# A change to a kernel

A Trainium2 kernel in raw Bass. Each change is traced through the code before it is run; then its result is given, and at the end why.

## The inputs

From the reference program:

~~~python
kernel_name = 'mk_adj_preln_d4_adj_512_2d96b9'
~~~

The reference program's inputs, by name, type and shape:

~~~text
x: float32 [3327, 512]
adj: int32 [3327, 3327]
L0_gnn_W_self: float32 [512, 512]
L0_gnn_b_self: float32 [512]
L0_gnn_W_nb: float32 [512, 512]
L0_gnn_b_nb: float32 [512]
L0_gnn_W_comb: float32 [1024, 512]
L0_gnn_b_comb: float32 [512]
L1_gnn_W: float32 [8, 512, 64]
L1_gnn_a: float32 [8, 128]
L2_gnn_W: float32 [4, 128, 128]
L2_gnn_a: float32 [4, 256]
L3_gnn_W: float32 [512, 512]
L3_gnn_a1: float32 [512]
L3_gnn_a2: float32 [512]
~~~

## The kernel

This version passes the check below. Parts that the changes do not touch are left out, as marked.

~~~python
import concourse.bass as bass
from concourse import mybir
from contextlib import ExitStack
N, D, P = 3327, 512, 128
NT = 26
NEG = -9000000000000000.0
HEADS = [1, 8, 4, 1]
FP32 = mybir.dt.float32
I32 = mybir.dt.int32
ALU = mybir.AluOpType
ACT = mybir.ActivationFunctionType
AX = mybir.AxisListType
class Turns:
    def __init__(self, nc, ctx, name):
        self.sems = {(e, n): ctx.enter_context(nc.semaphore(f"{name}_{e}{n}")) for e in ENGINES for n in (1, 16)}
        self.items = []
        self.last = None
    def turn(self, engine, fn, amount=1):
        item = {"engine": engine, "fn": fn, "amount": amount, "wait": None, "to": None}
        if self.last is not None:
            n = self.last["amount"]
            self.last["to"] = item["wait"] = self.sems[engine, n]
        self.items.append(item)
        self.last = item
    def dma(self, fn):
        self.turn("sync", fn, 16)
    def loop(self, count, body):
# ... lines 28 to 36 left out
        after = {"engine": "sync", "fn": None, "amount": 1, "wait": None, "to": None}
# ... lines 38 to 49 left out
                e.wait_ge(item["wait"], 16 if item["wait"] is self.sems[name, 16] else 1)
                e.sem_clear(item["wait"])
# ... lines 52 to 57 left out
ENGINES = ["sync", "tensor", "vector", "scalar", "gpsimd"]
def rsqrt_steps(y, var, hv, t, wide=False):
    guess = float(0x5F3759DF - (1 << 30) - (1 << 22))
    yield lambda e: e.tensor_scalar(hv, var, 1e-5, -0.5, ALU.add, ALU.mult)
    yield lambda e: e.tensor_scalar(y.bitcast(I32), hv.bitcast(I32), -0.5, guess, ALU.mult, ALU.add)
    for _ in range(3):
        if wide:
            yield lambda e: e.tensor_tensor(t, y, y, ALU.mult)
            yield lambda e: e.tensor_tensor(t, t, hv, ALU.mult)
            yield lambda e: e.scalar_tensor_tensor(y, t, 1.5, y, ALU.add, ALU.mult)
        else:
            yield lambda e: e.tensor_scalar(t, hv, y, y, ALU.mult, ALU.mult)
            yield lambda e: e.tensor_scalar(y, t, 1.5, y, ALU.add, ALU.mult)
def chain_dense(T, nc, g, dr):
    f = g["f"]
    ident, ps, ps2, ps3 = g["ident"], g["ps"], g["ps2"], g["ps3"]
    WE = g["WE"]
    hT = f(0, 4 * N).rearrange("p (k n) -> p k n", n=N)
    WH = f(13312, 26 * D).rearrange("p (t o) -> p t o", o=D)
    base = 13312 * 2
    DB, U = f(base, N), f(base + 3328, N)
    ADJ = f(base + 6656, N).bitcast(I32)
    V = f(base + 9984, N)
    PT = f(base + 13312, NT * P).rearrange("p (t i) -> p t i", i=P)
# ... lines 82 to 85 left out
    XT, YT, VT, H, HT, BI = (f(b2 + D * k, D) for k in range(6))
    W = f(b2 + 3328, 4 * D).rearrange("p (k o) -> p k o", k=4)
    W2 = f(b2 + 3328 + 4 * D, 4 * D).rearrange("p (k o) -> p k o", k=4)
    st = g["small"]
    WDB = f(x0, 4 * P).rearrange("p (k i) -> p k i", i=P)
    def at(e, i):
        return bass.ds(nc.s_assert_within(i * P - ((i + 7) >> 5), 0, N - P, skip_runtime_bounds_check_because="i < 26"), P)
# ... lines 93 to 108 left out
    for l in range(4):
        NH, F = HEADS[l], D // HEADS[l]
        T.dma(lambda e, i, l=l: e.dma_start(W.rearrange("p k o -> p (k o)"), dr["PW"][0 if l == 0 else l + 1]))
# ... lines 112 to 124 left out
            def tr(e, i):
                for k in range(4):
                    last = e.transpose(ps[:, k * P:(k + 1) * P], H[:, k * P:(k + 1) * P], ident)
                return last
# ... lines 129 to 132 left out
            def product(w, n, to):
                def mm(e, i):
                    for k in range(4):
                        last = e.matmul(ps[:, 0:n], HT[:, k * P:(k + 1) * P], w(k), start=k == 0, stop=k == 3)
                    return last
                T.turn("tensor", mm)
# ... lines 139 to 160 left out
                    def db(e, i, j=j, n=n):
                        for k in range(4):
                            last = e.matmul(ps[:, 0:n], WDB[:, k, :], hT[:, k, j:j + n], start=k == 0, stop=k == 3)
                        return last
# ... lines 165 to 189 left out
                    def tr(e, i, js=js, c=c):
                        for j, n in js:
                            last = e.transpose(ps[0:n, (j - c) * P:(j - c + 1) * P], U[:, j * P:j * P + n], ident)
                        return last
# ... lines 194 to 200 left out
                def mm(e, i):
                    for j in range(NT):
                        n = min(P, N - j * P)
                        last = e.matmul(ps2[:, 0:F], PT[0:n, j, :], WH[0:n, j, h * F:(h + 1) * F],
                                        start=j == 0, stop=j == NT - 1)
                    return last
# ... lines 207 to 212 left out
FP16 = mybir.dt.float16
U8 = mybir.dt.uint8
U32 = mybir.dt.uint32
NC = 5
NK = 16
SEG = 416
NSEG = 8
HALF = 256
ROW = 2 * HALF + 8
WIDE = 2 * HALF + 16
FAR = 4096.0
class Queues:
    def __init__(self, nc, ctx):
        self.nc, self.ctx = nc, ctx
        self.sem = {e: ctx.enter_context(nc.semaphore(f"q_{e}")) for e in ENGINES[1:]}
        self.count = dict.fromkeys(self.sem, 0)
        self.slots = {}
        self.marks = {}
        self.items = {e: [] for e in ENGINES}
    def op(self, engine, fn, key=None):
        if key is not None:
            self.count[engine] += 1
            assert key not in self.marks, key
            self.marks[key] = (self.sem[engine], self.count[engine])
        self.items[engine].append((fn, self.sem[engine] if key is not None else None, 1))
    def dma(self, engine, fn, slot, key):
        if slot not in self.slots:
            self.slots[slot] = [self.ctx.enter_context(self.nc.semaphore(f"d_{slot}")), 0]
        s = self.slots[slot]
        s[1] += 16
        self.marks[key] = (s[0], s[1])
        self.items[engine].append((fn, s[0], 16))
    def wait(self, engine, *keys):
        for key in keys:
            self.items[engine].append((None, key, 0))
    def emit(self, e, name):
        met = {}
        for fn, x, n in self.items[name]:
            if fn is None:
                sem, value = self.marks[x]
                if met.get(id(sem), 0) < value:
                    met[id(sem)] = value
                    e.wait_ge(sem, value)
            else:
                last = fn(e)
                if x is not None:
                    last.then_inc(x, n)
class Thread:
    def __init__(self, a=0.0, b=1.0):
        self.a, self.b = a, b
        self.ops = []
    def __call__(self, fn, *after, key=None, dep=True):
        self.ops.append((fn, after, key, dep))
def merged(Q, *threads):
    threads = [t for t in threads if t.ops]
    at = sorted((t.a + (t.b - t.a) * (n + 0.5) / len(t.ops), k, n) for k, t in enumerate(threads) for n in range(len(t.ops)))
    if Q.count["vector"]:
        Q.wait("vector", merged.last)
    last = {}
    for _, k, n in at:
        fn, after, key, dep = threads[k].ops[n]
        if dep and n:
            Q.wait("vector", last[k])
        Q.wait("vector", *after)
        last[k] = ("v", Q.count["vector"])
        Q.op("vector", fn, last[k])
        if key is not None:
            Q.marks[key] = Q.marks[last[k]]
        merged.last = last[k]
def sparse(Q, nc, g, dr):
    f, psum = g["f"], g["psum"]
    ident, WE = g["ident"], g["WE"]
    V, S, T, G, SP = "vector", "scalar", "tensor", "gpsimd", "sync"
    HALFROW = NSEG * SEG // 2
    NG = 4
    at = [0]
    def take(n, shape=None, dt=None):
        v = f(at[0], n)
        at[0] += n
        if dt is not None:
            v = v.bitcast(dt)
        return v if shape is None else v.rearrange(shape[0], **shape[1])
    X = take(NT * D, ("p (t o) -> p t o", dict(o=D)))
    SbW, STbW = take(NT * 160), take(NT * 160)
    Sb, STb = (v.bitcast(U8).rearrange("p (t e) -> p t e", t=NT) for v in (SbW, STbW))
    K1 = take(NT * 20, ("p (t c k) -> p t c k", dict(c=NC, k=NK)), U8)
    WLF = [take(4 * WIDE) for _ in range(2)]
    W0 = [w[:, 0:4 * D].rearrange("p (k o) -> p k o", k=4) for w in WLF]
    WL = [w.rearrange("p (k a o) -> p k a o", k=4, a=2) for w in WLF]
    IDX = take(NT * 6, ("p (t c) -> p t c", dict(c=6)), U32)
    SM = take(2 * NT * 16, ("p (a t h) -> p a t h", dict(a=2, h=16)))
    R = take(NT * 18, ("p (t c) -> p t c", dict(c=18)))
    NEGM = take(NT * NK, ("p (t k) -> p t k", dict(k=NK)))
    DEG, END, FL, RDEG, HS = take(NT), take(NT), take(NT), take(NT), take(4 * NT, ("p (k t) -> p k t", dict(k=4)))
    UPPER = take(P)
    I128, K16, EC, ROWID = take(P), take(NK), take(NC), take(1)
    hsum, mrow = take(4), take(ROW)
    small = [take(20) for _ in range(2)]
    fl = take(4)
    H = take(D)
    HT = [take(D, ("p (k i) -> p k i", dict(k=4))) for _ in range(2)]
    WO = [take(WIDE) for _ in range(2)]
    shared = at[0]
    ADJ = [take(N + 1) for _ in range(2)]
    S1, S2 = (take(4 * D, ("p (k o) -> p k o", dict(k=4))) for _ in range(2))
    PA, PB = (v[:, NT * 160 - 4 * D:].rearrange("p (k o) -> p k o", k=4) for v in (SbW, STbW))
    FREE = (NT * 160 - 4 * D) // 160
    AB = WO[1][:, 0:D]
    IO = take(HALFROW // 2, None, FP16)
    MARK = [take(HALFROW, None, FP16) for _ in range(2)]
    CAND, CAND2 = take(64), take(64)
    VO = take(D)
    tmp16 = take(NK)
    kk, colf, z5 = take(NC), take(NC), take(NC)
    tmp80 = take(NC * NK, ("p (c k) -> p c k", dict(c=NC)))
    E640, A640, STF = take(640), take(320, None, FP16), take(640)
    ST6, MV = take(NT * 6, ("p (t c) -> p t c", dict(c=6))), take(NT * 2, ("p (t c) -> p t c", dict(c=2)))
    RS, NM, HV, TT = take(NT), take(NT), take(NT), take(NT)
    assert at[0] <= g["arena_words"], at[0]
    at[0] = shared
    GB = [take(NC * WIDE, ("p (c o) -> p c o", dict(c=NC))) for _ in range(NG)]
    ST32 = take(640)
    SEL = [g["sel"][:, k, :] for k in range(3)] + [take(640)]
    DK = take(NC * NK * 8)
    EM = take(NK * 8)
    U5 = take(NC * 8, ("p (c h) -> p c h", dict(c=NC)))
    Y = take(D)
    VT = [take(D) for _ in range(2)]
    Y2 = VT[0]
    rden, u8 = take(8), take(8)
    assert at[0] <= g["arena_words"], at[0]
    p_q, p_ell, p_t, p_small = psum[:, 0, 0:80], psum[:, 0, 128:256], psum[:, 1, :], psum[:, 4, :]
    p_prep, p_bias = [psum[:, 5, :], psum[:, 6, :]], psum[:, 7, :]
    p_list, p_own = psum[:, 0, 0:NC * 18], [psum[:, 2, :], psum[:, 3, :]]
    p_num = [psum[:, 2:4, :], psum[:, 4:6, :]]
    p_wh = psum[:, 6:8, 0:HALF + 8]
    def rows(t):
        return min(P, N - t * P)
    def parts(t):
        return [(0, P)] if t < NT - 1 else [(0, 112), (112, rows(t))]
    def pool(fn, key, *after):
        if pool.last:
            Q.wait(G, pool.last)
        Q.wait(G, *after)
        Q.op(G, fn, key)
        pool.last = key
    pool.last = None
    def iota(out, pattern, base, mult, key):
        pool(lambda e: e.iota(out, pattern=pattern, base=base, channel_multiplier=mult,
                              allow_small_or_imprecise_dtypes=True), key)
    def pieces(engine, dst, src, t, slot, key):
        keys = []
        for q, (a, b) in enumerate(parts(t)):
            Q.dma(engine, lambda e, a=a, b=b: e.dma_start(dst(a, b), src(a, b)), f"{slot}_{q}", (*key, q))
            keys.append((*key, q))
        return keys
    def done(key, t):
        return [(*key, q) for q in range(len(parts(t)))]
    def load_adj(t):
        if t >= 2:
            Q.wait(SP, ("mark", t - 2))
        if t == NT - 1:
            Q.wait(SP, "adjpad")
        buf = ADJ[t % 2].bitcast(I32)
        pieces(SP, lambda a, b: buf[a:b, 0:N], lambda a, b: dr["adj"][t * P + a:t * P + b, :], t, f"adj{t % 2}", ("adj", t))
    def weights(l, key):
        slot, which = (l + 1) % 2, l + 1
        Q.wait(SP, ("pwout", which), *([("pwout", 0), ("pwout", 1)] if l < 3 else []))
        src = dr["PW"][which].rearrange("p (k a o) -> p k a o", k=4, a=2)
        for a in range(2):
            Q.dma(SP, lambda e, a=a: e.dma_start(WL[slot][:, :, a, 0:HALF], src[:, :, a, :]), f"wl{slot}{a}", (*key, a))
    def natural(x):
        return x.rearrange("(k p) o -> p k o", p=P)
    def prep_load(fn, slot, key, *after, engine=G):
        Q.wait(engine, *after)
        Q.dma(engine, fn, slot, key)
    def prep_loads(which):
        w, b = (("W_nb", "b_nb"), ("W_self", "b_self"))[which]
        half = D * (1 - which)
        engine = G if which else SP
        prep_load(lambda e: e.dma_start(PA, natural(dr[w])), f"pa{which}", ("pal", which), *([("ptr", 0, 3)] if which else []), engine=engine)
        prep_load(lambda e: e.dma_start(PB, natural(dr["W_comb"][half:half + D, :])), f"pb{which}", ("pbl", which),
                  *([("pbias", 0)] if which else []), engine=engine)
        prep_load(lambda e: e.dma_start(g["bcol"], dr[b].rearrange("(k p) -> p k", p=P), allow_slow_non_contiguous=True),
                  f"pbc{which}", ("pbc", which), *([("pbias", 0)] if which else []), engine=engine)
# ... lines 398 to 416 left out
    pool(lambda e: e.memset(WEall, 0.0), "we0")
    Q.dma(SP, lambda e: e.dma_start(g["brow"][0:1, 1, :], dr["b_comb"].rearrange("(a n) -> a n", a=1)), "bcomb", "bcomb")
    load_adj(0)
    prep_loads(0)
    load_adj(1)
    Q.dma(SP, lambda e: e.dma_start(X[:, 0:13, :], dr["x"][0:13 * P, :].rearrange("(t p) o -> p t o", p=P)), "xa", "xa")
    Q.wait(SP, "mrow0")
    Q.dma(SP, lambda e: e.dma_start(dr["T"][0][N:N + 1, :], mrow[0:1, 0:D]), "zero", "zero")
    def late_loads():
        Q.dma(SP, lambda e: e.dma_start(X[:, 13:25, :], dr["x"][13 * P:25 * P, :].rearrange("(t p) o -> p t o", p=P)), "xb", "xb")
        Q.wait(SP, "xpad")
        pieces(SP, lambda a, b: X[a:b, NT - 1, :], lambda a, b: dr["x"][(NT - 1) * P + a:(NT - 1) * P + b, :], NT - 1, "xc", ("xc",))
    def first_norm(t0, t1, key, *after):
        v = Thread()
        for t in range(t0, t1):
            v(lambda e, t=t: e.bn_stats(ST6[:, t, :], X[:, t, :]), *(after if t == t0 else []), dep=False)
        for t in range(t0, t1):
            v(lambda e, t=t: e.bn_aggr(MV[:, t, :], ST6[:, t, :]), dep=t == t0)
        for fn in rsqrt_steps(RS[:, t0:t1], MV[:, t0:t1, 1], HV[:, t0:t1], TT[:, t0:t1], True):
            v(fn)
        v(lambda e: e.scalar_tensor_tensor(NM[:, t0:t1], MV[:, t0:t1, 0], -1.0, RS[:, t0:t1], ALU.mult, ALU.mult), key=key)
        return v
    def prep_bank(key, fn, after, out):
        bank = p_prep[len(prep_bank.keys) % 2]
        if len(prep_bank.keys) >= 2:
            Q.wait(T, prep_bank.keys[-2])
        Q.wait(T, *after)
        for c in range(4):
            Q.op(T, lambda e, c=c: fn(e, bank, c), key if c == 3 else None)
        Q.wait(S, key, *out[2])
        Q.op(S, lambda e: e.activation(out[1], bank, ACT.Copy), out[0])
        prep_bank.keys.append(out[0])
    prep_bank.keys = []
    def prep_transposed(name, src, dst, loaded, free):
        for k in range(4):
            prep_bank(("ptr", name, k),
                      lambda e, bank, c, k=k: e.transpose(bank[:, c * P:(c + 1) * P], src[:, c, k * P:(k + 1) * P], ident),
                      [loaded, "ident"], (("pc", name, k), dst[:, k, :], free))
    def prep_product(which, k):
        prep_bank(("pm", which, k),
                  lambda e, bank, c: e.matmul(bank, S1[:, c, k * P:(k + 1) * P], PB[:, c, :], start=c == 0, stop=c == 3),
                  [("pc", which, 3), ("pbl", which)], (("pw", which, k), W0[which][:, k, :], []))
        if k == 3:
            Q.marks["w", 10 * which] = Q.marks["pw", which, 3]
    def prep_bias(which):
        Q.wait(T, ("pbc", which), ("pbl", which))
        for c in range(4):
            Q.op(T, lambda e, c=c: e.matmul(p_bias[0:1, :], g["bcol"][:, c:c + 1], PB[:, c, :], start=which == 0 and c == 0,
                                            stop=False), ("pbias", which) if c == 3 else None)
        if which:
            Q.wait(T, "bcomb", "ones")
            Q.op(T, lambda e: e.matmul(p_bias[0:1, :], g["ones"][0:1, 0:1], g["brow"][0:1, 1, :], start=False, stop=True), "pbsum")
            Q.wait(S, "pbsum")
            Q.op(S, lambda e: e.activation(g["brow"][0:1, 0, :], p_bias[0:1, :], ACT.Copy), "bias")
    def prep_out(which):
        src = W0[which] if which < 2 else S1
        prep_load(lambda e: e.dma_start(dr["PW"][which], src.rearrange("p k o -> p (k o)")), f"pw{which}", ("pwout", which),
                  *([("pw", which, 3)] if which < 2 else []))
    def prep_scores(l, s, *ready):
        NH, F = HEADS[l], D // HEADS[l]
        if l < 3:
            src = dr[f"a{l}"][:, s * F:(s + 1) * F].rearrange("(q h) o -> q h o", q=1)
        else:
            src = dr[f"a3{s}"].rearrange("(q h o) -> q h o", q=1, h=1)
        prep_load(lambda e: e.dma_start(AB.rearrange("p (h o) -> p h o", h=NH), src.broadcast_to([P, NH, F])), "ab", ("ab", l, s))
        pool(lambda e: e.tensor_tensor(S2, S1, AB.unsqueeze(1).broadcast_to([P, 4, D]), ALU.mult), ("pmul", l, s),
             ("ab", l, s), *ready)
    def prep_reduce(l, s):
        v = Thread()
        NH, F = HEADS[l], D // HEADS[l]
        v(lambda e: e.tensor_reduce(WE[:, l - 1, :, 8 - 8 * s:8 - 8 * s + NH], S2.rearrange("p k (h o) -> p k h o", o=F), AX.X, ALU.add),
          ("pmul", l, s), "we0", key=("pred", l, s))
        return v
    def prep_later():
        prep_out(0)
        prep_out(1)
        Q.wait(G, "bias")
        Q.dma(G, lambda e: e.dma_start(dr["PB"], g["brow"][0:1, 0, :]), "pbout", "pbout")
        for h in range(8):
            prep_load(lambda e, h=h: e.dma_start(S1[:, :, h * 64:(h + 1) * 64], natural(dr["W1"][h])), f"s1_{h}", ("s1", h),
                      ("pm", 1, 3))
        prep_scores(1, 0, *[("s1", h) for h in range(8)], ("pm", 1, 3))
        prep_out(2)
        Q.wait(G, ("pmul", 1, 0))
        prep_scores(1, 1, ("pred", 1, 0))
        raw = S2[:, 0, :].rearrange("p (h o) -> p h o", h=4)
        prep_load(lambda e: e.dma_start(raw, dr["W2"].rearrange("h p o -> p h o")), "w2", "w2", ("pred", 1, 1))
        parts4 = [[(0, 1), (1, -1), (2, -1), (3, -1)], [(1, 1), (0, 1), (3, -1), (2, 1)],
                  [(2, 1), (3, 1), (0, 1), (1, -1)], [(3, 1), (2, -1), (1, 1), (0, 1)]]
        for q in range(4):
            for b in range(4):
                c, sign = parts4[q][b]
                dst = S1[:, b, :].rearrange("p (h q o) -> p h q o", h=4, q=4)[:, :, q, :]
                pool(lambda e, dst=dst, c=c, sign=sign: e.tensor_scalar(dst, raw[:, :, c * 32:(c + 1) * 32], float(sign), None, ALU.mult),
                     ("ham", q, b), "w2", ("pwout", 2))
        Q.wait(G, ("ham", 3, 3))
        prep_out(3)
        prep_scores(2, 0)
        Q.wait(G, ("pmul", 2, 0))
        prep_scores(2, 1, ("pred", 2, 0))
        prep_load(lambda e: e.dma_start(S2, natural(dr["W3"])), "w3", "w3", ("pred", 2, 1))
        prep_scores(3, 0, ("pc", 3, 3))
        prep_out(4)
        Q.wait(G, ("pmul", 3, 0))
        prep_scores(3, 1, ("pred", 3, 0))
    def node_h(t, m, scale, bias, *after):
        n = rows(t)
        Q.wait(S, *after)
        if m:
            Q.wait(S, ("tr", m - 1))
        Q.op(S, lambda e: e.activation(H[0:n, :], X[0:n, t, :], ACT.Relu, bias=bias[0:n, :], scale=scale[0:n, :]), ("h", m))
    def node_tr(t, m):
        n = rows(t)
        Q.wait(T, ("h", m))
        if m:
            Q.wait(T, ("ht", m - 1))
        for k in range(4):
            Q.op(T, lambda e, k=k: e.transpose(p_t[:, k * P:k * P + n], H[0:n, k * P:(k + 1) * P], ident[0:n, 0:n]),
                 ("tr", m) if k == 3 else None)
    def node_ht(t, m, sums):
# ... lines 537 to 545 left out
        else:
            Q.op(S, lambda e: e.activation(ht[:, :, 0:n], p_t.rearrange("p (k i) -> p k i", k=4)[:, :, 0:n], ACT.Copy),
                 ("ht", m))
    def mark(t):
        Q.wait(S, *done(("adj", t), t), ("mark0", t % 2))
        if t >= 2:
            Q.wait(S, ("scan", t - 2))
        Q.op(S, lambda e: e.activation(MARK[t % 2][:, 0:N], ADJ[t % 2].bitcast(I32)[:, 0:N], ACT.Sign), ("mark", t))
    def scan(t):
        v = Thread()
        mk = MARK[t % 2]
        v(lambda e: e.tensor_tensor(mk.rearrange("p (a n) -> p a n", a=2), mk.rearrange("p (a n) -> p a n", a=2),
                                    IO.unsqueeze(1).broadcast_to([P, 2, HALFROW]), ALU.mult), ("mark", t), "io")
        for s in range(NSEG):
            v(lambda e, s=s: e.max(CAND[:, s * 8:s * 8 + 8], mk[:, s * SEG:(s + 1) * SEG]), dep=s == 0,
              key=("scan", t) if s == NSEG - 1 else None)
        r = R[:, t, :]
        v(lambda e: e.tensor_scalar(CAND2[:, 32:64], CAND[:, 32:64], 0.0, float(HALFROW), ALU.is_gt, ALU.mult))
        v(lambda e: e.tensor_reduce(FL[:, t:t + 1], CAND.rearrange("p (s k) -> p s k", k=8)[:, :, 7], AX.X, ALU.max), dep=False)
        v(lambda e: e.tensor_tensor(CAND[:, 32:64], CAND[:, 32:64], CAND2[:, 32:64], ALU.add))
        v(lambda e: e.max(r[:, 0:8], CAND))
        v(lambda e: e.match_replace(CAND2, r[:, 0:8], CAND, 0.0))
        v(lambda e: e.max(r[:, 8:16], CAND2))
        v(lambda e: e.tensor_scalar(tmp16, r[:, 0:16], 0.0, 0.0, ALU.is_gt, ALU.add, accum_out=DEG[:, t:t + 1]))
        v(lambda e: e.tensor_scalar(tmp16[:, 0:1], DEG[:, t:t + 1], 0.0, float(N + 1), ALU.is_equal, ALU.mult))
        v(lambda e: e.tensor_scalar(DEG[:, t:t + 1], DEG[:, t:t + 1], 1.0, None, ALU.max), key=("deg", t))
        v(lambda e: e.tensor_tensor(r[:, 0:1], r[:, 0:1], tmp16[:, 0:1], ALU.add), dep=False)
        v(lambda e: e.tensor_copy(r[:, 17:18], ROWID), "rowid", dep=False)
        v(lambda e: e.tensor_scalar(NEGM[:, t, :], K16, DEG[:, t:t + 1], -1e30, ALU.is_ge, ALU.mult), "k16",
          key=("r", t))
        return v
    def off(t):
        Q.wait(T, ("deg", t), "upper")
        if t:
            Q.wait(T, ("end", t - 1))
        Q.op(T, lambda e: e.matmul(p_small[:, 0:1], UPPER, DEG[:, t:t + 1], start=True, stop=True), ("off", t))
    def spread(t):
        v = Thread(0.3, 0.8)
        r = R[:, t, :]
        v(lambda e: e.tensor_copy(r[:, 16:17], p_small[:, 0:1]), ("off", t), ("r", t))
        v(lambda e: e.tensor_tensor(END[:, t:t + 1], DEG[:, t:t + 1], p_small[:, 0:1], ALU.add), key=("end", t), dep=False)
        v(lambda e: e.tensor_scalar(A640, E640, r[:, 16:17], None, ALU.is_ge), "e640")
        v(lambda e: e.scalar_tensor_tensor(STF, E640, END[:, t:t + 1], A640, ALU.is_lt, ALU.mult),
          *([("stb", t - 1), ("edges", t - 1)] if t else []), key=("stf", t))
        return v
    def lists(t):
        v = Thread(0.25, 1.0)
        pe = p_list.rearrange("p (c k) -> p c k", k=18)
        v(lambda e: e.tensor_tensor(kk, EC, pe[:, :, 16], ALU.subtract), ("edges", t), "ec")
        v(lambda e: e.tensor_tensor(K1[:, t, :, :], K16.unsqueeze(1).broadcast_to([P, NC, NK]),
                                    kk.unsqueeze(2).broadcast_to([P, NC, NK]), ALU.is_equal))
        v(lambda e: e.tensor_tensor(Sb[:, t, :].rearrange("p (c i) -> p c i", c=NC), I128.unsqueeze(1).broadcast_to([P, NC, P]),
                                    pe[:, :, 17:18].broadcast_to([P, NC, P]), ALU.is_equal), "i128",
          *([("pm", 1, 3), ("pbias", 1)] if t >= FREE else []), dep=False)
        v(lambda e: e.tensor_tensor(tmp80, K1[:, t, :, :], pe[:, :, 0:NK], ALU.mult), key=("sb", t))
        v(lambda e: e.tensor_reduce(colf, tmp80, AX.X, ALU.add))
        v(lambda e: e.tensor_scalar(z5, colf, 0.0, FAR, ALU.is_equal, ALU.mult))
        v(lambda e: e.scalar_tensor_tensor(IDX[:, t, 0:NC], colf, -1.0, z5, ALU.add, ALU.add), key=("idx", t))
        return v
    def edges(t):
        Q.wait(T, ("stf", t))
        if t:
            Q.wait(T, ("sb", t - 1))
        for c in range(NC):
            Q.op(T, lambda e, c=c: e.matmul(p_list[:, c * 18:(c + 1) * 18], STF[:, c * P:(c + 1) * P], R[:, t, :], start=True, stop=True),
                 ("edges", t) if c == NC - 1 else None)
    def stb(t):
        Q.wait(S, ("stf", t), *([("pm", 1, 3), ("pbias", 1)] if t >= FREE else []))
        Q.op(S, lambda e: e.activation(STb[:, t, :], STF, ACT.Copy), ("stb", t))
    def own(t, which, part):
        n = rows(t)
        key = ("pa", "pb")[which]
        dst = p_own[which]
        if part == 0:
            Q.wait(T, ("ht", t), ("w", 10 * which), "bias", "ones")
            if t:
                Q.wait(T, (("wo", "vo")[which], t - 1))
        for k in (2 * part, 2 * part + 1):
            last = k == 3 and which == 0
# ... lines 625 to 629 left out
    def own_out(t, which):
        n = rows(t)
        buf = VO if which else WO[0]
        dst = p_own[which]
        name = ("tout", "vout")[which]
        Q.wait(S, (("pa", "pb")[which], t))
        if t:
            Q.wait(S, *done((name, 0, t - 1), t - 1))
        Q.op(S, lambda e: e.activation(buf[0:n, 0:D], dst[0:n, :], ACT.Copy), (("wo", "vo")[which], t))
        Q.wait(SP, (("wo", "vo")[which], t))
        to = dr["V"] if which else dr["T"][0]
        pieces(SP, lambda a, b: to[t * P + a:t * P + b, :], lambda a, b: buf[a:b, 0:D], t, name, (name, 0, t))
    def first_h(t):
        node_h(t, t, RS[:, t:t + 1], NM[:, t:t + 1], "ln0a" if t < 13 else "ln0b")
    def unit(t, which, part):
        if t == 0 and which == part == 0:
            first_h(0)
            node_tr(0, 0)
            node_ht(0, 0, False)
        own(t, which, part)
        if part:
            own_out(t, which)
        if t + 1 < NT:
            if (which, part) == (0, 0):
                first_h(t + 1)
            if (which, part) == (0, 1):
                node_tr(t + 1, t + 1)
            if (which, part) == (1, 0):
                node_ht(t + 1, t + 1, False)
# ... lines 659 to 665 left out
    prep_loads(1)
    prep_later()
    reduces = {7: (1, 0), 9: (1, 1), 12: (2, 0), 14: (2, 1), 18: (3, 0), 20: (3, 1)}
    mark(0)
    spent = 0.0
    for t in range(NT + 2):
        mine = []
        while work and spent + work[0][0] <= total * (t + 1) / NT + 0.01:
            spent += work[0][0]
            mine.append(work.pop(0)[1])
# ... lines 676 to 688 left out
        if t == 16:
            prep_transposed(3, S2, S1, "w3", [("pwout", 3), ("pmul", 2, 1)])
        merged(Q, *([scan(t)] if t < NT else []), *([spread(t - 1)] if 0 <= t - 1 < NT else []),
               *([lists(t - 2)] if 0 <= t - 2 < NT else []),
               *([first_norm(0, 13, "ln0a", "xa")] if t == 2 else []),
               *([first_norm(13, NT, "ln0b", "xb", "xpad", *done(("xc",), NT - 1))] if t == 6 else []),
               *([prep_reduce(*reduces[t])] if t in reduces else []))
        if t + 2 < NT:
            load_adj(t + 2)
        if t == 0:
            late_loads()
    end = Thread()
    end(lambda e: e.tensor_reduce(fl[:, 0:1], FL, AX.X, ALU.max), ("idx", NT - 1))
    end(lambda e: e.tensor_reduce(fl[:, 1:2], R[:, :, 15], AX.X, ALU.max), dep=False)
    end(lambda e: e.tensor_reduce(fl[:, 2:3], END, AX.X, ALU.max), dep=False)
    end(lambda e: e.reciprocal(RDEG, DEG), dep=False)
    end(lambda e: e.tensor_scalar(fl[:, 2:3], fl[:, 2:3], float(NC * P), None, ALU.is_gt))
    end(lambda e: e.tensor_reduce(fl[:, 3:4], fl[:, 0:3], AX.X, ALU.max), key="fl")
    Q.wait(T, "fl", ("end", NT - 1))
    Q.op(T, lambda e: e.matmul(p_small[:, 0:1], g["ones"], fl[:, 3:4], start=True, stop=True), "flag0")
    end(lambda e: e.tensor_scalar(g["flag"], p_small[:, 0:1], 0.5, None, ALU.is_gt), "flag0", key="flag")
    merged(Q, end)
    for s in range(NG):
        pool(lambda e, s=s: e.memset(GB[s].rearrange("p c o -> p (c o)"), 0.0), ("g0", s), "flag", ("stb", NT - 1),
             ("vo", NT - 1), *done(("vout", 0, NT - 1), NT - 1))
    pool(lambda e: e.memset(VT[(NT - 1) % 2][96:P, :], 0.0), "vpad")
    def layer(l):
        NH, F = HEADS[l], D // HEADS[l]
        width = ROW if l else D
        par = l % 2
        if l < 3:
            Q.wait(SP, ("mean", l - 1) if l >= 1 else ("proj", NT - 1), ("proj", NT - 1))
            weights(l + 1, ("w", l + 1))
            Q.wait(S, ("mean", l - 1) if l >= 1 else ("proj", NT - 1), ("proj", NT - 1))
# ... lines 723 to 725 left out
        def gather(t):
            i, s = l * NT + t, t % NG
            if t == 0:
                Q.wait(G, *[k for u in range(NT) for k in done(("tout", l, u), u)], ("meanout", l) if l else "zero",
                       *[("g0", u) for u in range(NG)], ("idx", NT - 1))
            if t >= NG:
                Q.wait(G, ("pg", i - NG))
            elif l:
                Q.wait(G, *[("pg", l * NT - u) for u in range(1, NG + 1)])
            for c in range(NC):
                Q.dma(G, lambda e, c=c: e.indirect_dma_start(
                    GB[s][:, c, 0:width], None, dr["T"][l],
                    bass.IndirectOffsetOnAxis(ap=IDX[:, t, c:c + 1], axis=0), bounds_check=N, oob_is_err=False),
                    f"g{s}{c}", ("g", i, c))
        def sel(t):
            i = l * NT + t
            if i >= 4:
                Q.wait(S, ("num", i - 4))
            if i == 3:
                Q.wait(S, ("g0", 0))
            Q.op(S, lambda e: e.activation(SEL[i % 4], Sb[:, t, :], ACT.Copy), ("sel", i))
        def st32(t):
            i = l * NT + t
            if i == NT:
                Q.wait(S, ("g0", 0))
            if i > NT:
                Q.wait(S, ("sme", i - 1))
            Q.op(S, lambda e: e.activation(ST32, STb[:, t, :], ACT.Copy), ("st32", i))
        def scores(t):
            v = Thread(0.15, 0.2)
            i, s = l * NT + t, t % NG
            d = GB[s][:, :, HALF:HALF + NH]
            dk = DK[:, 0:NC * NK * NH].rearrange("p (c k h) -> p c k h", c=NC, k=NK)
            v(lambda e: e.tensor_tensor(dk, K1[:, t, :, :].unsqueeze(3).broadcast_to([P, NC, NK, NH]),
                                        d.unsqueeze(2).broadcast_to([P, NC, NK, NH]), ALU.mult),
              *[("g", i, c) for c in range(NC)], *([("ell", i - 1)] if i > NT else []), key=("dk", i))
            return v
        def highest(t):
            v = Thread(0.55, 0.95)
            i = l * NT + t
            em = EM[:, 0:NK * NH].rearrange("p (k h) -> p k h", k=NK)
            v(lambda e: e.tensor_tensor(em, p_ell[:, 0:NK * NH].rearrange("p (k h) -> p k h", k=NK),
                                        NEGM[:, t, :].unsqueeze(2).broadcast_to([P, NK, NH]), ALU.add), ("ell", i), key=("em", i))
            v(lambda e: e.tensor_reduce(u8[:, 0:NH], EM[:, 0:NK * NH].rearrange("p (k h) -> p h k", k=NK), AX.X, ALU.max))
            sm = SM[:, par, t, :]
            v(lambda e: e.tensor_tensor(u8[:, 0:NH], u8[:, 0:NH], sm[:, 0:NH], ALU.add), ("sm", l, t), "sm0")
            v(lambda e: e.scalar_tensor_tensor(sm[:, 8:8 + NH], u8[:, 0:NH], 0.2, u8[:, 0:NH], ALU.mult, ALU.max), key=("m8", i))
            return v
        def less_highest(t):
            v = Thread(0.35, 0.6)
            i, s = l * NT + t, t % NG
            d = GB[s][:, :, HALF:HALF + NH]
            pq = p_q[:, 0:NC * 16].rearrange("p (c h) -> p c h", h=16)
            v(lambda e: e.tensor_tensor(U5[:, :, 0:NH], d, pq[:, :, 0:NH], ALU.add), ("sme", i), *([("ell", i + 1)] if t + 1 < NT else []),
              *([("exp", i - 1)] if i > NT else []))
            v(lambda e: e.scalar_tensor_tensor(U5[:, :, 0:NH], U5[:, :, 0:NH], 0.2, U5[:, :, 0:NH], ALU.mult, ALU.max))
            v(lambda e: e.tensor_tensor(U5[:, :, 0:NH], U5[:, :, 0:NH], pq[:, :, 8:8 + NH], ALU.subtract))
            v(lambda e: e.tensor_scalar(U5[:, :, 0:NH], U5[:, :, 0:NH], 0.0, None, ALU.min), key=("u5", i))
            return v
        def ell(t, c):
            i = l * NT + t
            if c == 0:
                Q.wait(T, ("dk", i), ("sel", i), *([("em", i - 1)] if i > NT else []))
            Q.op(T, lambda e: e.matmul(p_ell[:, 0:NK * NH], SEL[i % 4][:, c * P:(c + 1) * P],
                                       DK[:, c * NK * NH:(c + 1) * NK * NH],
                                       start=c == 0, stop=c == NC - 1), ("ell", i) if c == NC - 1 else None)
        def to_edges(t, c):
            i = l * NT + t
            if c == 0:
                Q.wait(T, ("m8", i), ("st32", i), *([("u5", i - 1)] if i > NT else []))
            Q.op(T, lambda e: e.matmul(p_q[:, c * 16:(c + 1) * 16], ST32[:, c * P:(c + 1) * P], SM[:, par, t, :],
                                       start=True, stop=True), ("sme", i) if c == NC - 1 else None)
        def exp(t):
            i = l * NT + t
            Q.wait(S, ("u5", i))
            Q.op(S, lambda e: e.activation(GB[t % NG][:, :, HALF:HALF + NH], U5[:, :, 0:NH], ACT.Exp), ("exp", i))
        def weigh(t, c0, c1):
# ... lines 803 to 812 left out
                    def fn(e, both=both, p=p):
                        both = both.rearrange("p a (h o) -> p a h o", o=F)
                        weight = p.rearrange("p (a h) -> p a h", a=2).unsqueeze(3).broadcast_to([P, 2, NH // 2, F])
                        return e.tensor_tensor(both, both, weight, ALU.mult)
                v(fn, ("exp", i), key=("pgc", j), dep=False)
            return v
        def sums(t, c):
            i, s = l * NT + t, t % NG
            j = i * NC + c
            num = p_num[i % 2]
            if c == 0:
                Q.wait(T, ("sel", i), *([("y", i - 2)] if i >= 2 else []))
            Q.wait(T, ("pgc", j) if l else ("g", i, c))
            first, last = c == 0, c == NC - 1
            both = [(num[:, 0, :], GB[s][:, c, 0:D])]
            if l:
                both = [(num[:, 0, 0:HALF + 8], GB[s][:, c, 0:HALF + 8]), (num[:, 1, 0:HALF], GB[s][:, c, HALF + 8:ROW])]
# ... lines 830 to 869 left out
        def finish_out(t):
            i = l * NT + t
            if l == 3:
                out = VT[t % 2]
                Q.wait(SP, ("y", i))
                pieces(SP, lambda a, b: dr["out"][t * P + a:t * P + b, :], lambda a, b: out[a:b, :], t, f"out{t % 2}", ("out", t))
                return
            m = i + NT
            node_h(t, m, small[m % 2][:, 8:9], small[m % 2][:, 9:10], ("ln", m))
        def products(t, k):
            n = rows(t)
            m = (l + 1) * NT + t
            w, ht = WL[l % 2], HT[m % 2]
            if k == 0:
                Q.wait(T, ("ht", m), ("w", l + 1, 0), ("w", l + 1, 1), ("we", l + 1), ("wo", m - 1))
            for a in range(2):
                Q.op(T, lambda e, a=a: e.matmul(p_wh[0:n, a, :], ht[:, k, 0:n], w[:, k, a, :], start=k == 0, stop=k == 3),
                     ("proj", m) if k == 3 and a == 1 else None)
        def products_out(t):
# ... lines 889 to 892 left out
            if t >= 2:
                Q.wait(S, *done(("tout", l + 1, t - 2), t - 2))
            else:
                Q.wait(S, *[k for u in (NT - 2, NT - 1) for k in done(("tout", l, u), u)])
            Q.op(S, lambda e: e.activation(buf.rearrange("p (a o) -> p a o", a=2)[0:n, :, :], p_wh[0:n, :, :], ACT.Copy), ("wo1", m))
            Q.op(S, lambda e: e.activation(SM[0:n, (l + 1) % 2, t, 0:8], p_wh[0:n, 1, HALF:HALF + 8], ACT.Copy), ("wo", m))
            Q.marks["sm", l + 1, t] = Q.marks["wo", m]
            Q.wait(SP, ("wo1", m))
            pieces(SP, lambda a, b: dr["T"][l + 1][t * P + a:t * P + b, :], lambda a, b: buf[a:b, 0:ROW], t, f"to{t % 2}", ("tout", l + 1, t))
        def load_v(t):
            if t >= 2:
                Q.wait(SP, ("y", t - 2))
            else:
                Q.wait(SP, "vpad", *[k for u in range(NT) for k in done(("vout", 0, u), u)])
            pieces(SP, lambda a, b: VT[t % 2][a:b, :], lambda a, b: dr["V"][t * P + a:t * P + b, :], t, f"v{t % 2}", ("vin", t))
        more = l < 3
# ... lines 909 to 951 left out
        if more:
# ... lines 953 to 966 left out
            Q.wait(T, ("mrow", l))
            Q.wait(SP, ("mrow", l))
            Q.dma(SP, lambda e: e.dma_start(dr["T"][l + 1][N:N + 1, :], mrow[0:1, :]), "meanout", ("meanout", l + 1))
    for l in range(4):
        layer(l)
    Q.wait(SP, *[k for t in (NT - 2, NT - 1) for k in done(("out", t), t)], *[("pwout", k) for k in range(5)], "pbout")
_W = {"W_self": "L0_gnn_W_self", "b_self": "L0_gnn_b_self", "W_nb": "L0_gnn_W_nb", "b_nb": "L0_gnn_b_nb",
      "W_comb": "L0_gnn_W_comb", "b_comb": "L0_gnn_b_comb", "W1": "L1_gnn_W", "a1": "L1_gnn_a",
      "W2": "L2_gnn_W", "a2": "L2_gnn_a", "W3": "L3_gnn_W", "a30": "L3_gnn_a1", "a31": "L3_gnn_a2"}
def program(nc, ins, out):
    dr = {k: ins[v] for k, v in _W.items()}
    dr.update(x=ins["x"], adj=ins["adj"], out=out)
    with ExitStack() as ctx:
        def scratch(name, shape):
            return nc.dram_tensor(name, shape, FP32, kind="Internal").ap()
# ... lines 982 to 991 left out
        arena = ctx.enter_context(nc.sbuf_tensor("arena", [P, words], FP32))
        misc = ctx.enter_context(nc.sbuf_tensor("misc", [P, 1536], FP32))
        sel = ctx.enter_context(nc.sbuf_tensor("sel", [P, 3, 640], FP32))
        flag = ctx.enter_context(nc.sbuf_tensor("flag", [P, 1], I32))
        psum = ctx.enter_context(nc.psum_tensor("psum", [P, 8, D], FP32))
        def f(o, n):
            return arena[:, o:o + n]
# ... lines 999 to 1004 left out
        def run(name, emit):
            with nc.Block(name) as block:
                for engine, on in zip(ENGINES, (block.sync, block.tensor, block.vector, block.scalar, block.gpsimd)):
                    on(lambda e, engine=engine: emit(e, engine))
        Q = Queues(nc, ctx)
# ... lines 1010 to 1013 left out
        def fallback(e, name):
            full = e.value_load(g["flag"][0:1, 0:1], min_val=0, max_val=1)
            with e.If(full == 1):
                Dn.emit(e, name)
        run("dense", fallback)
_INS = ["x", "adj", *_W.values()]
def kernel(**inputs):
# ... lines 1021 to 1026 left out
    for name in _INS:
        a = _np.ascontiguousarray(inputs[name])
        arrays[f"in_{name}"] = a
        args[name] = nc.dram_tensor(f"in_{name}", a.shape, _mybir.dt.from_np(a.dtype), kind="ExternalInput").ap()
    out = nc.dram_tensor("out_0", (N, D), _mybir.dt.float32, kind="ExternalOutput").ap()
# ... lines 1032 to 1035 left out
~~~

## The check

Each version is built for the chip and then run in the instruction-level simulator with its race detector on. The run must end, and the outputs must be finite and agree with the reference within bounds. A version can fail by a data race, a semaphore race, a deadlock, NaN or inf, wrong values, a read of memory that it has not written, or a refusal by the build. The simulator fills memory that was never written with NaN and refuses most reads of bytes that still belong to an earlier tile.

## Change 1, to the kernel above

~~~diff
--- before.py
+++ after.py
@@ -220,6 +220,7 @@
 HALF = 256
 ROW = 2 * HALF + 8
 WIDE = 2 * HALF + 16
+MID = 1664.0
 FAR = 4096.0
 class Queues:
     def __init__(self, nc, ctx):
@@ -304,6 +305,7 @@
     R = take(NT * 18, ("p (t c) -> p t c", dict(c=18)))
     NEGM = take(NT * NK, ("p (t k) -> p t k", dict(k=NK)))
     DEG, END, FL, RDEG, HS = take(NT), take(NT), take(NT), take(NT), take(4 * NT, ("p (k t) -> p k t", dict(k=4)))
+    R16 = [take(9, None, FP16) for _ in range(2)]
     UPPER = take(P)
     I128, K16, EC, ROWID = take(P), take(NK), take(NC), take(1)
     hsum, mrow = take(4), take(ROW)
@@ -325,13 +327,14 @@
     tmp16 = take(NK)
     kk, colf, z5 = take(NC), take(NC), take(NC)
     tmp80 = take(NC * NK, ("p (c k) -> p c k", dict(c=NC)))
-    E640, A640, STF = take(640), take(320, None, FP16), take(640)
+    E640, A640, STF = take(640), take(320, None, FP16), take(320, None, FP16)
     ST6, MV = take(NT * 6, ("p (t c) -> p t c", dict(c=6))), take(NT * 2, ("p (t c) -> p t c", dict(c=2)))
     RS, NM, HV, TT = take(NT), take(NT), take(NT), take(NT)
     assert at[0] <= g["arena_words"], at[0]
     at[0] = shared
     GB = [take(NC * WIDE, ("p (c o) -> p c o", dict(c=NC))) for _ in range(NG)]
-    ST32 = take(640)
+    ST16 = take(320, None, BF16)
+    SM3, rest, Q5 = take(24, None, BF16), take(16), take(80, ("p (c h) -> p c h", dict(c=NC)))
     SEL = [g["sel"][:, k, :] for k in range(3)] + [take(640)]
     DK = take(NC * NK * 8)
     EM = take(NK * 8)
@@ -341,7 +344,7 @@
     Y2 = VT[0]
     rden, u8 = take(8), take(8)
     assert at[0] <= g["arena_words"], at[0]
-    p_q, p_ell, p_t, p_small = psum[:, 0, 0:80], psum[:, 0, 128:256], psum[:, 1, :], psum[:, 4, :]
+    p_q, p_ell, p_t, p_small = psum[:, 0, 0:240], psum[:, 0, 256:384], psum[:, 1, :], psum[:, 4, :]
     p_prep, p_bias = [psum[:, 5, :], psum[:, 6, :]], psum[:, 7, :]
     p_list, p_own = psum[:, 0, 0:NC * 18], [psum[:, 2, :], psum[:, 3, :]]
     p_num = [psum[:, 2:4, :], psum[:, 4:6, :]]
@@ -419,13 +422,17 @@
     load_adj(0)
     prep_loads(0)
     load_adj(1)
-    Q.dma(SP, lambda e: e.dma_start(X[:, 0:13, :], dr["x"][0:13 * P, :].rearrange("(t p) o -> p t o", p=P)), "xa", "xa")
+    GROUPS = [(0, 5), (5, 13), (13, NT)]
+    def load_x(k):
+        a, b = GROUPS[k]
+        b = min(b, NT - 1)
+        Q.dma(SP, lambda e: e.dma_start(X[:, a:b, :], dr["x"][a * P:b * P, :].rearrange("(t p) o -> p t o", p=P)), f"x{k}", ("x", k))
+        if k == 2:
+            Q.wait(SP, "xpad")
+            pieces(SP, lambda a, b: X[a:b, NT - 1, :], lambda a, b: dr["x"][(NT - 1) * P + a:(NT - 1) * P + b, :], NT - 1, "xc", ("xc",))
+    load_x(0)
     Q.wait(SP, "mrow0")
     Q.dma(SP, lambda e: e.dma_start(dr["T"][0][N:N + 1, :], mrow[0:1, 0:D]), "zero", "zero")
-    def late_loads():
-        Q.dma(SP, lambda e: e.dma_start(X[:, 13:25, :], dr["x"][13 * P:25 * P, :].rearrange("(t p) o -> p t o", p=P)), "xb", "xb")
-        Q.wait(SP, "xpad")
-        pieces(SP, lambda a, b: X[a:b, NT - 1, :], lambda a, b: dr["x"][(NT - 1) * P + a:(NT - 1) * P + b, :], NT - 1, "xc", ("xc",))
     def first_norm(t0, t1, key, *after):
         v = Thread()
         for t in range(t0, t1):
@@ -570,7 +577,6 @@
         v(lambda e: e.tensor_scalar(tmp16[:, 0:1], DEG[:, t:t + 1], 0.0, float(N + 1), ALU.is_equal, ALU.mult))
         v(lambda e: e.tensor_scalar(DEG[:, t:t + 1], DEG[:, t:t + 1], 1.0, None, ALU.max), key=("deg", t))
         v(lambda e: e.tensor_tensor(r[:, 0:1], r[:, 0:1], tmp16[:, 0:1], ALU.add), dep=False)
-        v(lambda e: e.tensor_copy(r[:, 17:18], ROWID), "rowid", dep=False)
         v(lambda e: e.tensor_scalar(NEGM[:, t, :], K16, DEG[:, t:t + 1], -1e30, ALU.is_ge, ALU.mult), "k16",
           key=("r", t))
         return v
@@ -582,7 +588,11 @@
     def spread(t):
         v = Thread(0.3, 0.8)
         r = R[:, t, :]
-        v(lambda e: e.tensor_copy(r[:, 16:17], p_small[:, 0:1]), ("off", t), ("r", t))
+        r16 = R16[t % 2]
+        v(lambda e: e.tensor_scalar(r16[:, 0:NK], r[:, 0:NK], -MID, None, ALU.add), ("r", t), *([("edges", t - 2)] if t >= 2 else []))
+        v(lambda e: e.tensor_copy(r16[:, 17:18], ROWID), "rowid", dep=False)
+        v(lambda e: e.tensor_copy(r16[:, 16:17], p_small[:, 0:1]), ("off", t), dep=False)
+        v(lambda e: e.tensor_copy(r[:, 16:17], p_small[:, 0:1]), dep=False)
         v(lambda e: e.tensor_tensor(END[:, t:t + 1], DEG[:, t:t + 1], p_small[:, 0:1], ALU.add), key=("end", t), dep=False)
         v(lambda e: e.tensor_scalar(A640, E640, r[:, 16:17], None, ALU.is_ge), "e640")
         v(lambda e: e.scalar_tensor_tensor(STF, E640, END[:, t:t + 1], A640, ALU.is_lt, ALU.mult),
@@ -597,17 +607,17 @@
         v(lambda e: e.tensor_tensor(Sb[:, t, :].rearrange("p (c i) -> p c i", c=NC), I128.unsqueeze(1).broadcast_to([P, NC, P]),
                                     pe[:, :, 17:18].broadcast_to([P, NC, P]), ALU.is_equal), "i128",
           *([("pm", 1, 3), ("pbias", 1)] if t >= FREE else []), dep=False)
+        v(lambda e: e.tensor_scalar(z5, pe[:, :, 17], 0.0, FAR, ALU.is_equal, ALU.mult), dep=False)
         v(lambda e: e.tensor_tensor(tmp80, K1[:, t, :, :], pe[:, :, 0:NK], ALU.mult), key=("sb", t))
         v(lambda e: e.tensor_reduce(colf, tmp80, AX.X, ALU.add))
-        v(lambda e: e.tensor_scalar(z5, colf, 0.0, FAR, ALU.is_equal, ALU.mult))
-        v(lambda e: e.scalar_tensor_tensor(IDX[:, t, 0:NC], colf, -1.0, z5, ALU.add, ALU.add), key=("idx", t))
+        v(lambda e: e.scalar_tensor_tensor(IDX[:, t, 0:NC], colf, MID - 1.0, z5, ALU.add, ALU.add), key=("idx", t))
         return v
     def edges(t):
         Q.wait(T, ("stf", t))
         if t:
             Q.wait(T, ("sb", t - 1))
         for c in range(NC):
-            Q.op(T, lambda e, c=c: e.matmul(p_list[:, c * 18:(c + 1) * 18], STF[:, c * P:(c + 1) * P], R[:, t, :], start=True, stop=True),
+            Q.op(T, lambda e, c=c: e.matmul(p_list[:, c * 18:(c + 1) * 18], STF[:, c * P:(c + 1) * P], R16[t % 2], start=True, stop=True),
                  ("edges", t) if c == NC - 1 else None)
     def stb(t):
         Q.wait(S, ("stf", t), *([("pm", 1, 3), ("pbias", 1)] if t >= FREE else []))
@@ -640,7 +650,7 @@
         to = dr["V"] if which else dr["T"][0]
         pieces(SP, lambda a, b: to[t * P + a:t * P + b, :], lambda a, b: buf[a:b, 0:D], t, name, (name, 0, t))
     def first_h(t):
-        node_h(t, t, RS[:, t:t + 1], NM[:, t:t + 1], "ln0a" if t < 13 else "ln0b")
+        node_h(t, t, RS[:, t:t + 1], NM[:, t:t + 1], ("ln0", [a <= t < b for a, b in GROUPS].index(True)))
     def unit(t, which, part):
         if t == 0 and which == part == 0:
             first_h(0)
@@ -666,6 +676,7 @@
     prep_loads(1)
     prep_later()
     reduces = {7: (1, 0), 9: (1, 1), 12: (2, 0), 14: (2, 1), 18: (3, 0), 20: (3, 1)}
+    norms = {2: 0, 5: 1, 8: 2}
     mark(0)
     spent = 0.0
     for t in range(NT + 2):
@@ -690,13 +701,19 @@
             prep_transposed(3, S2, S1, "w3", [("pwout", 3), ("pmul", 2, 1)])
         merged(Q, *([scan(t)] if t < NT else []), *([spread(t - 1)] if 0 <= t - 1 < NT else []),
                *([lists(t - 2)] if 0 <= t - 2 < NT else []),
-               *([first_norm(0, 13, "ln0a", "xa")] if t == 2 else []),
-               *([first_norm(13, NT, "ln0b", "xb", "xpad", *done(("xc",), NT - 1))] if t == 6 else []),
+               *([first_norm(*GROUPS[norms[t]], ("ln0", norms[t]), ("x", norms[t]),
+                             *(["xpad", *done(("xc",), NT - 1)] if norms[t] == 2 else []))] if t in norms else []),
                *([prep_reduce(*reduces[t])] if t in reduces else []))
         if t + 2 < NT:
             load_adj(t + 2)
-        if t == 0:
-            late_loads()
+        if t in (1, 3):
+            load_x((t + 1) // 2)
+    clear = Thread()
+    for s in range(NG):
+        clear(lambda e, s=s: e.memset(GB[s].rearrange("p c o -> p (c o)"), 0.0), ("idx", NT - 1), ("stb", NT - 1), ("mark", NT - 1),
+              ("vo", NT - 1), *done(("vout", 0, NT - 1), NT - 1), ("pwout", 4), ("pmul", 3, 1), ("pm", 1, 3), key=("g0", s), dep=False)
+    clear(lambda e: e.memset(VT[(NT - 1) % 2][96:P, :], 0.0), key="vpad", dep=False)
+    merged(Q, clear)
     end = Thread()
     end(lambda e: e.tensor_reduce(fl[:, 0:1], FL, AX.X, ALU.max), ("idx", NT - 1))
     end(lambda e: e.tensor_reduce(fl[:, 1:2], R[:, :, 15], AX.X, ALU.max), dep=False)
@@ -708,10 +725,6 @@
     Q.op(T, lambda e: e.matmul(p_small[:, 0:1], g["ones"], fl[:, 3:4], start=True, stop=True), "flag0")
     end(lambda e: e.tensor_scalar(g["flag"], p_small[:, 0:1], 0.5, None, ALU.is_gt), "flag0", key="flag")
     merged(Q, end)
-    for s in range(NG):
-        pool(lambda e, s=s: e.memset(GB[s].rearrange("p c o -> p (c o)"), 0.0), ("g0", s), "flag", ("stb", NT - 1),
-             ("vo", NT - 1), *done(("vout", 0, NT - 1), NT - 1))
-    pool(lambda e: e.memset(VT[(NT - 1) % 2][96:P, :], 0.0), "vpad")
     def layer(l):
         NH, F = HEADS[l], D // HEADS[l]
         width = ROW if l else D
@@ -727,7 +740,9 @@
             i, s = l * NT + t, t % NG
             if t == 0:
                 Q.wait(G, *[k for u in range(NT) for k in done(("tout", l, u), u)], ("meanout", l) if l else "zero",
-                       *[("g0", u) for u in range(NG)], ("idx", NT - 1))
+                       ("idx", NT - 1))
+            if l == 0 and t < NG:
+                Q.wait(G, ("g0", t))
             if t >= NG:
                 Q.wait(G, ("pg", i - NG))
             elif l:
@@ -750,7 +765,7 @@
                 Q.wait(S, ("g0", 0))
             if i > NT:
                 Q.wait(S, ("sme", i - 1))
-            Q.op(S, lambda e: e.activation(ST32, STb[:, t, :], ACT.Copy), ("st32", i))
+            Q.op(S, lambda e: e.activation(ST16, STb[:, t, :], ACT.Copy), ("st32", i))
         def scores(t):
             v = Thread(0.15, 0.2)
             i, s = l * NT + t, t % NG
@@ -769,17 +784,21 @@
             v(lambda e: e.tensor_reduce(u8[:, 0:NH], EM[:, 0:NK * NH].rearrange("p (k h) -> p h k", k=NK), AX.X, ALU.max))
             sm = SM[:, par, t, :]
             v(lambda e: e.tensor_tensor(u8[:, 0:NH], u8[:, 0:NH], sm[:, 0:NH], ALU.add), ("sm", l, t), "sm0")
-            v(lambda e: e.scalar_tensor_tensor(sm[:, 8:8 + NH], u8[:, 0:NH], 0.2, u8[:, 0:NH], ALU.mult, ALU.max), key=("m8", i))
+            v(lambda e: e.scalar_tensor_tensor(sm[:, 8:8 + NH], u8[:, 0:NH], 0.2, u8[:, 0:NH], ALU.mult, ALU.max))
+            v(lambda e: e.tensor_copy(SM3[:, 0:16], sm), *([("sme", i - 1)] if i > NT else []))
+            v(lambda e: e.tensor_tensor(rest, sm, SM3[:, 0:16], ALU.subtract))
+            v(lambda e: e.tensor_copy(SM3[:, 16:32], rest))
+            v(lambda e: e.tensor_tensor(SM3[:, 32:48], rest, SM3[:, 16:32], ALU.subtract), key=("m8", i))
             return v
         def less_highest(t):
             v = Thread(0.35, 0.6)
             i, s = l * NT + t, t % NG
             d = GB[s][:, :, HALF:HALF + NH]
-            pq = p_q[:, 0:NC * 16].rearrange("p (c h) -> p c h", h=16)
-            v(lambda e: e.tensor_tensor(U5[:, :, 0:NH], d, pq[:, :, 0:NH], ALU.add), ("sme", i), *([("ell", i + 1)] if t + 1 < NT else []),
-              *([("exp", i - 1)] if i > NT else []))
+            v(lambda e: e.tensor_reduce(Q5, p_q.rearrange("p (c a h) -> p c h a", c=NC, a=3), AX.X, ALU.add), ("sme", i),
+              *([("ell", i + 1)] if t + 1 < NT else []), key=("q5", i))
+            v(lambda e: e.tensor_tensor(U5[:, :, 0:NH], d, Q5[:, :, 0:NH], ALU.add), *([("exp", i - 1)] if i > NT else []))
             v(lambda e: e.scalar_tensor_tensor(U5[:, :, 0:NH], U5[:, :, 0:NH], 0.2, U5[:, :, 0:NH], ALU.mult, ALU.max))
-            v(lambda e: e.tensor_tensor(U5[:, :, 0:NH], U5[:, :, 0:NH], pq[:, :, 8:8 + NH], ALU.subtract))
+            v(lambda e: e.tensor_tensor(U5[:, :, 0:NH], U5[:, :, 0:NH], Q5[:, :, 8:8 + NH], ALU.subtract))
             v(lambda e: e.tensor_scalar(U5[:, :, 0:NH], U5[:, :, 0:NH], 0.0, None, ALU.min), key=("u5", i))
             return v
         def ell(t, c):
@@ -792,8 +811,8 @@
         def to_edges(t, c):
             i = l * NT + t
             if c == 0:
-                Q.wait(T, ("m8", i), ("st32", i), *([("u5", i - 1)] if i > NT else []))
-            Q.op(T, lambda e: e.matmul(p_q[:, c * 16:(c + 1) * 16], ST32[:, c * P:(c + 1) * P], SM[:, par, t, :],
+                Q.wait(T, ("m8", i), ("st32", i), *([("q5", i - 1)] if i > NT else []))
+            Q.op(T, lambda e: e.matmul(p_q[:, c * 48:(c + 1) * 48], ST16[:, c * P:(c + 1) * P], SM3,
                                        start=True, stop=True), ("sme", i) if c == NC - 1 else None)
         def exp(t):
             i = l * NT + t
~~~

### Trace

1. The hunks in diff order.
 - Constant `MID = 1664.0` joins the module constants.
 - Two `R16` tiles are added, 18 fp16 values each, in the permanent part of the arena.
 - `STF` becomes fp16 (320 words). `ST32` becomes `ST16 = take(320, None, BF16)`. `SM3` (48 values, BF16), `rest` and `Q5` are new.
 - `p_q` grows to bank 0 columns 0:240, and `p_ell` moves to 256:384.
 - The x loads and first norms become three groups: keys `("x", k)` and `("ln0", k)`, with norms at t = 2, 5, 8.
 - `scan` no longer writes `r[:, 17]`. `spread` fills `R16`. `lists` takes `z5` from column 17 and adds `MID - 1.0`. `edges` multiplies by `R16`.
 - The `GB` and `VT` memsets move from the Pool queue after `flag` to a vector thread `clear` before `end`. The gather waits on `("g0", t)` slot by slot.
 - `highest` splits `sm` into three parts in `SM3`. `less_highest` reduces `p_q` into `Q5`. `to_edges` writes 48 columns per chunk and waits on `q5`.

2. Fp16 lists. `r[:, 0:16]` holds values from 0 to `N + 1` = 3328, so `r - MID` lies in [-1664, 1664], which fp16 holds exactly. The prefix from `p_small` reaches at most 127 * 16 = 2032, also exact. A valid edge gives `IDX` = column - 1664 + 1663 = column - 1. An empty slot has column 17 equal to 0 and gets 1663 + 4096 = 5759, beyond `bounds_check=N`. Does row 0 have a nonzero `ROWID`? Its iota is left out; `Sb` compares `I128` with column 17, and a zero id would make empty slots match row 0, so base 1 is consistent but not proved.

3. Order on `R16`. At t = 2, slot 0 is rewritten after `("edges", 0)`, its last reader. The next three copies follow on the same engine, and `stf` comes later on the vector count that `edges(2)` waits for. At t = 25 slot 1 waits on `("edges", 23)`. `("off", t)` is awaited before column 16 is copied, and `off(t + 1)` waits on `("end", t)`, a later op. Closed.

4. `z5` moves before `tmp80` with `dep=False`. It reads `pe` after the thread's first wait on `("edges", t)`, and `edges(t + 1)` waits for `("sb", t)`, a later vector count. The previous reader, `IDX` of t - 1, belongs to an earlier `merged` call, whose last op is awaited at the start. Closed.

5. Space. The first layout gains 18 words and loses 320 in `STF`. The second gains 18 + 320 + 24 + 16 + 80 = 458 and loses 640. Both shrink.

6. The new names. `take(320, None, BF16)` and `take(24, None, BF16)` evaluate `BF16` in `sparse`. Where is it bound? Lines 8 to 12 bind `FP32`, `I32`, `ALU`, `ACT` and `AX`. Counting from line 1, `def loop` is line 27, so nothing is hidden in the header. The later module constants include `FP16`, `U8`, `U32`, then `NC` onward through `FAR`. The hunk adds only `MID` there. `from concourse import mybir` does not import a bare `BF16`, and `sparse` has no argument or printed assignment of that name. An assignment later inside `sparse` would not help, since `take` uses it first.

7. Could an omitted line bind it? Omissions before `sparse` fall in `Turns` and `chain_dense`; a local there would not reach `sparse`. Lines 207 to 212 stand after the body of `mm`, inside `chain_dense`, and directly before `FP16 = mybir.dt.float16`. A module line there cannot be excluded, but none is printed. On the printed code, Python raises a NameError while `sparse` lays out its tiles, before any instruction is simulated.

8. Split scores, supposing the name existed. `sm` is copied to bf16, subtracted, and split twice more, and three parts keep about 24 bits. `ST16` holds zeros and ones. Five matmuls write 5 * 48 = 240 columns, all in bank 0. The reduction views (c a h) as (c h a) and sums the three parts. `SM3` waits for `("sme", i - 1)`, and `to_edges` waits for `("q5", i - 1)`. The vector reads one PSUM tensor. Closed.

9. The `GB` clear. It lies over `ADJ`, `S1`, `S2`, `STF`, `VO` and scratch. The waits on `mark`, `pwout` 4, `pmul`, `stb`, `vo`, `vout` and `idx` cover the readers on other engines. `fl`, `FL`, `R`, `END` and `DEG`, read by `end`, lie before `shared`. Closed for SBUF.

10. The removed wait on `"flag"`. Formerly every gather followed `g0`, which followed `flag`. Now `g0` precedes `end`. The `flag` op reads `p_small[:, 0:1]` in bank 4. At layer 0, i = 1, `num = p_num[1]` is `psum[:, 4:6, :]`, and `num[:, 0, :]` is bank 4. The printed waits of `sums(1)` are `("sel", 1)` and `("g", 1, c)`; the `y` wait starts at i = 2. `flag0` precedes it on TensorE, but nothing printed orders the vector read of `flag` before that write. The Trainium skill's PSUM page says two engines on the same bank and quadrant at once collide. The scheduling loop and part of `sums` are left out, so this is a likely race, not a proved one.

11. The x groups. `ln0` 1 is first used by `first_h(5)`, emitted in `unit(4)`. The contents of `work` are left out, so its emission trip cannot be formed. `load_x(1)` at t = 1 and `load_x(2)` at t = 3 precede norms at 5 and 8. No fault is proved.

12. Weighing. The unbound `BF16` stops construction on every schedule. The unordered bank 4 read is a second fault that could appear only in a kernel that builds. The forecast is that the build fails first, at the `ST16` line, with the bank 4 race as the next candidate should the name be bound on an unseen line.

Verdict before the run: the build refuses it (chance of passing: 9 in 100).

### Result

The version failed with a data race.

~~~text
PsumBankConflict: PSUM bank conflict (core 0): DVE READ(psum) and the earlier PE WRITE(psum) both use PSUM bank 4, partitions 0-31, and nothing orders them: the earlier instruction is PE instruction #592 and engine DVE is only synchronized with PE instructions through #584.
Prior Instruction I-1225 :  PE Matmult wait:S[d_g12]>=16 out=[dt.float32@psum_set+2048:[[4096, 128], [1, 512]]] in=[dt.float32@arena_set+35608:[[49700, 128], [1, 512]], dt.float32@sel_set+896:[[1920, 128], [1, 128]]] start_tensor_calc=False stop_tensor_calc=False tile_size=(128, 128) tile_position=(0, 0) 
Current Instruction I-6134 : DVE TensorScalarPtr wait:S[q_tensor]>=154 out=[dt.int32@flag_set:[[1, 128], [1, 1]]] in=[dt.float32@psum_set+2048:[[4096, 128], [1, 1]], 0.5] op0=AluOpType.is_gt reverse0=False op1=AluOpType.bypass reverse1=False apply_transpose=False is_tensor_scalar_addr=False is_scalar_tensor_tensor=False is_tensor_tensor_scan=False negate_second_output=False  update:S[q_vector]++1
~~~

## Trying a fix

Step 10: the PE write, `wait:S[d_g12]>=16` at `psum_set+2048`, is `sums(1)` of layer 0 into bank 4; the DVE instruction is `flag` reading `p_small`. The repair makes TensorE wait for `"flag"` there, so the early clears and gathers keep their new place.

~~~diff
--- before.py
+++ after.py
@@ -841,5 +841,5 @@
             num = p_num[i % 2]
             if c == 0:
-                Q.wait(T, ("sel", i), *([("y", i - 2)] if i >= 2 else []))
+                Q.wait(T, ("sel", i), *([("y", i - 2)] if i >= 2 else []), *(["flag"] if i == 1 else []))
             Q.wait(T, ("pgc", j) if l else ("g", i, c))
             first, last = c == 0, c == NC - 1
~~~

`flag` now ends before the first matmul of `sums(1)`, the first sum into bank 4; later sums follow on the same engine. `flag` needs only `flag0`, queued earlier on TensorE, so no wait cycle arises. The space totals stay unchanged. Banks 2 and 3 are covered by `("vo", NT - 1)` and the `tout` waits. The remaining risk is the bf16 score split and its new bank 0 order in layers 1 to 3, which the failure may have hidden, and the left-out users of `p_small`. Chance of passing: 84 in 100.

The patched version passed the check.

The run confirms that the wait orders the `flag` read before `sums(1)`, and that the bf16 scores feared in the forecast stay within bounds; the patched version was not run on a chip. The patch cures the fault. It holds those bank 4 matmuls, and whatever TensorE has queued behind them, until `flag` is done. A wait on `"flag"` in the first `gather` would also serve, but holds back all gathers. "`flag` needs only `flag0`" omits the earlier vector ops of `clear` and `end` and their waits; none of these waits for a sum of layer 0, so there is still no cycle.

## Why change 1 failed

The deciding rule is in the Trainium skill's PSUM page: two engines may not touch one bank and quadrant together, whichever columns they use. That page gives an error and wrong read data on a chip, so harm is possible there; the matmul could also overwrite the flag sum (not run). Before the change every `GB` memset waited for `"flag"`, and the first gather waited for every `("g0", u)`, so `g` implied `flag`.

The trace in hindsight. Step 10 had the right pair, the right bank and the removed link. Its "a likely race, not a proved one" was a fair limit while lines that could hold another wait are left out; the message settles that nothing orders the pair.

Step 7 went wrong. Step 6 truly found no printed binding of `BF16`; step 7 conceded that a module line among those left out "cannot be excluded", then treated the name as unbound. The run reached simulated instructions, so it was bound. Step 12 compounded this with "stops construction on every schedule". The printed evidence settled neither way, so it should not have outranked step 10.

Step 9 named too much under the `GB` clear. The four `GB` tiles take 4 * 5 * 528 = 10560 words, and `ADJ`, `S1` and `S2` take 10752 from the same start, so `STF` and `VO` lie beyond the clear. The extra waits do no harm to its conclusion.

The arithmetic of steps 2, 5 and 8 recounts correctly: 1663 + 4096 = 5759, 458 words against 640, 240 columns. `BF16` was no fault: the patched version uses it too and passes.

To carry over. When an operation that waited for a key is moved ahead of it, list every later access that relied on that wait through the operation's own key, including PSUM banks reused under another name such as `p_small` and `p_num`. A name not printed as bound is no finding while lines that could bind it are left out.
